# A change to a kernel

A Trainium2 kernel in Tile for eight cores. Each change is traced through the code before it is run; then its result is given, and at the end why.

## The inputs

From the reference program:

~~~python
kernel_name = 'mk_seq_postln_d1_jaxref_r8_28d2cb'
~~~

The reference program's inputs, by name, type and shape, before any split over the cores:

~~~text
L0_attn_x: bfloat16 [4, 1024, 128]
L0_attn_W_Q: bfloat16 [128, 128]
L0_attn_W_K: bfloat16 [128, 128]
L0_attn_W_V: bfloat16 [128, 128]
L0_attn_W_O: bfloat16 [128, 128]
L0_ffn_Wg: bfloat16 [128, 8]
L0_ffn_bg: bfloat16 [8]
L0_ffn_W1: bfloat16 [8, 128, 512]
L0_ffn_b1: bfloat16 [8, 512]
L0_ffn_W2: bfloat16 [8, 512, 128]
L0_ffn_b2: bfloat16 [8, 128]
~~~

## The kernel

This version passes the check below.

~~~python
import numpy as np
from contextlib import ExitStack
from concourse import bass, mybir
from concourse.masks import make_identity
BF = mybir.dt.bfloat16
F32 = mybir.dt.float32
A = mybir.AluOpType
F = mybir.ActivationFunctionType
AX = mybir.AxisListType
B, S, D, H, DK, E, HID = 4, 1024, 128, 16, 8, 8, 512
NQ = 512
SC = 1.0 / float(np.sqrt(8.0))
def input_shard_spec():
    return {"L0_attn_x": (("core_a", "core_b"), None, None)}
def _bf16(a):
    import ml_dtypes
    return np.ascontiguousarray(a.astype(np.float32)).astype(ml_dtypes.bfloat16)
def _tables():
    theta = 1.0 / 10000.0 ** (np.arange(0, DK, 2, dtype=np.float32) / DK)
    ang = np.arange(S, dtype=np.float32)[None, :] * theta.astype(np.float32)[:, None]
    cos, sin = np.cos(ang), np.sin(ang)
    cos8 = np.concatenate([cos, cos], 0)
    sin8 = np.concatenate([-sin, sin], 0)
    ktab = np.tile(np.concatenate([cos8, cos8, sin8, sin8], 0), (4, 1))
    qfull = np.tile(np.concatenate([cos8, sin8, cos8, sin8], 0), (4, 1))
    per = np.zeros((2, 128, NQ + 64), np.float32)
    rowid = np.zeros((2, 128, 4), np.float32)
    for p in range(2):
        q = np.arange(NQ)
        rows = 4 * (q // 2) + 2 * p + q % 2
        per[p, :, :256] = qfull[:, rows[:256]]
        per[p, :, 256:320] = rows[None, :64] >= np.arange(128)[:, None]
        per[p, :, 320:] = qfull[:, rows[256:]]
        rowid[p] = rows.reshape(4, 128).T
    return _bf16(ktab), _bf16(per), rowid
class K:
    pass
def kernel(tc, ins, outs):
    nc = tc.nc
    x = ins["L0_attn_x"]
    out = outs[0]
    ktab_np, per_np, rowid_np = _tables()
    ktab_d = nc.inline_tensor(ktab_np, name="ktab")
    per_d = nc.inline_tensor(per_np, name="pertab")
    rowid_d = nc.inline_tensor(rowid_np, name="rowidtab")
    st = ExitStack()
    with st:
        cp = st.enter_context(tc.sbuf_pool(name="const", bufs=1))
        wp = st.enter_context(tc.sbuf_pool(name="work", bufs=3))
        pa = st.enter_context(tc.psum_pool(name="pacc", bufs=2))
        att = ExitStack()
        pp = att.enter_context(tc.psum_pool(name="ps", bufs=3))
        cache = {}
        def acc_tile(shape, dt, name):
            return pa.tile(shape, dt, name=name, tag="acc")
        def ct(shape, dt, name):
            if name not in cache:
                cache[name] = cp.tile(shape, dt, name=name)
            return cache[name]
        ET = mybir.EngineType
        st.enter_context(tc.manual_schedule(engines={ET.PE, ET.DVE, ET.Activation}))
        par_pe = nc.tensor.partition_id() % 2
        wqk = cp.tile([128, 2, D], BF, name="wqk")
        xk = cp.tile([128, 8, D], BF, name="xk")
        xkv = x[0].rearrange("(t s) d -> s t d", s=128)
        nc.sync.dma_start(xk[:, 0:4, :], xkv[:, 0:4, :])
        nc.scalar.dma_start(wqk[:, 0, :], ins["L0_attn_W_Q"][:, :])
        nc.scalar.dma_start(wqk[:, 1, :], ins["L0_attn_W_K"][:, :])
        pid = nc.sync.partition_id()
        par = pid % 2
        ktab = cp.tile([128, S], BF, name="ktabs")
        per = cp.tile([128, NQ + 64], BF, name="per")
        nc.sync.dma_start(per[:, 0:320], per_d[bass.ds(par, 1), :, 0:320].rearrange("o a b -> (o a) b"))
        nc.scalar.dma_start(ktab[:, 0:512], ktab_d[:, 0:512])
        wv = cp.tile([128, D], BF, name="wv")
        nc.sync.dma_start(wv[:], ins["L0_attn_W_V"][:, :])
        nc.sync.dma_start(xk[:, 4:8, :], xkv[:, 4:8, :])
        nc.sync.dma_start(ktab[:, 512:1024], ktab_d[:, 512:1024])
        nc.sync.dma_start(per[:, 320:576], per_d[bass.ds(par, 1), :, 320:576].rearrange("o a b -> (o a) b"))
        wo = cp.tile([128, D], BF, name="wo")
        nc.sync.dma_start(wo[:], ins["L0_attn_W_O"][:, :])
        xq = cp.tile([128, 2, 2, D], BF, name="xq")
        xv = x[0].rearrange("(h k p m) d -> p k h (m d)", h=2, p=2, m=2)
        nc.sync.dma_start(xq[:].rearrange("k h m d -> k h (m d)"), xv[bass.ds(par, 1)].rearrange("o k h f -> (o k) h f"))
        rowid = cp.tile([128, 4], F32, name="rowid")
        nc.sync.dma_start(rowid[:], rowid_d[bass.ds(par, 1)].rearrange("o a b -> (o a) b"))
        wg = cp.tile([128, E], BF, name="wg")
        nc.sync.dma_start(wg[:], ins["L0_ffn_Wg"][:, :])
        wgr0 = cp.tile([128, E], BF, name="wgr0")
        nc.sync.dma_start(wgr0[:], ins["L0_ffn_Wg"][0:1, :].rearrange("a b -> (a b)").partition_broadcast(128))
        b2 = cp.tile([E, D], BF, name="b2")
        nc.sync.dma_start(b2[:], ins["L0_ffn_b2"][:, :])
        w1 = cp.tile([128, E, HID], BF, name="w1")
        nc.sync.dma_start(w1[:], ins["L0_ffn_W1"][:, :, :].rearrange("e f h -> f e h"))
        w1r0 = cp.tile([128, E, HID], BF, name="w1r0")
        nc.sync.dma_start(w1r0[:], ins["L0_ffn_W1"][:, 0, :].partition_broadcast(128))
        w2 = cp.tile([128, E, 4, D], BF, name="w2")
        nc.sync.dma_start(w2[:], ins["L0_ffn_W2"][:, :, :].rearrange("e (c h) f -> h e c f", h=128))
        ident = cp.tile([128, 128], BF, name="ident")
        make_identity(nc, ident[:])
        va = cp.tile([128, 8, H, 9], BF, name="va")
        nc.gpsimd.memset(va[:, :, :, 8], 1.0)
        odd_bufs = []
        for g in range(4):
            ob = cp.tile([128, 2, 4, 128], BF, name=f"odd{g}")
            nc.gpsimd.memset(ob[:, :, :, 0:64], 0.0)
            odd_bufs.append(ob)
        onec = cp.tile([128, 1], BF, name="onec")
        nc.gpsimd.memset(onec[:], 1.0)
        mhalf = cp.tile([128, 2], F32, name="mhalf")
        nc.gpsimd.memset(mhalf[:], -0.5)
        iot = cp.tile([128, 2, E], F32, name="iot")
        nc.gpsimd.iota(iot[:], pattern=[[0, 2], [1, E]], base=0, channel_multiplier=0, allow_small_or_imprecise_dtypes=True)
        mask = per[:, 256:320]
        x1h, x1l = [], []
        for part in range(2):
            th = cp.tile([128, 2, 128], BF, name=f"x1h{part}")
            nc.gpsimd.memset(th[:, :, 0:1], 1.0)
            tl = cp.tile([128, 2, 128], BF, name=f"x1l{part}")
            nc.gpsimd.memset(tl[:, :, 0:1], 0.0)
            x1h.append(th)
            x1l.append(tl)
        wgd = cp.tile([128, E], F32, name="wgd")
        wgh = cp.tile([128, E], BF, name="wgh")
        wgl = cp.tile([128, E], BF, name="wgl")
        nc.gpsimd.tensor_tensor(wgd[:], wg[:], wgr0[:], op=A.subtract)
        nc.gpsimd.tensor_copy(wgh[:], wgd[:])
        nc.gpsimd.tensor_tensor(wgl[:], wgd[:], wgh[:], op=A.subtract)
        nc.gpsimd.dma_start(wgh[0:1], ins["L0_ffn_bg"][:][None, :])
        pq = cp.tile([128, H, 2, 2, 8], BF, name="pq")
        pk = cp.tile([128, H, 2, 2, 8], BF, name="pk")
        idv = ident[:].rearrange("d (h e) -> d h e", e=8)
        wqp0 = cp.tile([128, 2, 128], BF, name="wqp0")
        wqpr = cp.tile([128, 2, 384], BF, name="wqpr")
        xT = cp.tile([128, S], BF, name="xT")
        wvT = cp.tile([128, 128], BF, name="wvT")
        woT = cp.tile([128, 128], BF, name="woT")
        q2 = cp.tile([128, 4, NQ], BF, name="q2")
        k2 = cp.tile([128, 4, S], BF, name="k2")
        xTq = xT[:].rearrange("d (k p m) -> d k p m", p=2, m=2)
        def build_perm(a, b):
            for r in range(2):
                nc.vector.tensor_copy(pq[:, a:b, r, 0, :], idv[:, a:b])
                nc.vector.tensor_copy(pq[:, a:b, r, 1, 0:4], idv[:, a:b, 4:8])
                nc.vector.tensor_copy(pq[:, a:b, r, 1, 4:8], idv[:, a:b, 0:4])
            for r in range(2):
                nc.vector.tensor_copy(pk[:, a:b, 0, r, :], idv[:, a:b])
                nc.vector.tensor_copy(pk[:, a:b, 1, r, 0:4], idv[:, a:b, 4:8])
                nc.vector.tensor_copy(pk[:, a:b, 1, r, 4:8], idv[:, a:b, 0:4])
        def pad_weights(ps, a, b, dst):
            for i, pm in enumerate((pq, pk)):
                nc.tensor.matmul(ps, lhsT=wqk[:, i, :], rhs=pm[:, a:b].rearrange("d h a b e -> d (h a b e)"), start=True, stop=True) if False else \
                    nc.tensor.matmul(ps[:, i, 0:32 * (b - a)], lhsT=wqk[:, i, :], rhs=pm[:, a:b].rearrange("d h a b e -> d (h a b e)"), start=True, stop=True)
            nc.scalar.copy(dst[:], ps[:, :, 0:32 * (b - a)])
        def xtrans(h):
            ps = acc_tile([128, 4, 128], BF, "xT_ps")
            for t in range(4):
                nc.tensor.transpose(ps[:, t, :], xk[:, 4 * h + t, :], ident[:])
            nc.vector.tensor_copy(xT[:, h * 512:(h + 1) * 512], ps[:].rearrange("d t s -> d (t s)"))
        def wtrans(dst, src, copy):
            ps = acc_tile([128, 128], BF, "wt_ps")
            nc.tensor.transpose(ps[:], src[:], ident[:])
            copy(dst[:], ps[:])
        def wpad(i, g):
            return wqp0[:, i, :] if g == 0 else wqpr[:, i, (g - 1) * 128:g * 128]
        def project(g, h):
            if g == 0 and h == 0:
                ps = pp.tile([128, 2, 512], F32, name="pj", tag="sc")
            def kk():
                pk_ = ps[:, 1, :] if g == 0 and h == 0 else acc_tile([128, 512], F32, "pjk")[:]
                nc.tensor.matmul(pk_, lhsT=wpad(1, g), rhs=xT[:, h * 512:(h + 1) * 512], start=True, stop=True)
                nc.vector.tensor_tensor(k2[:, g, h * 512:(h + 1) * 512], pk_, ktab[:, h * 512:(h + 1) * 512], op=A.mult)
            def qq():
                pq_ = ps[:, 0, 0:256] if g == 0 and h == 0 else acc_tile([128, 256], F32, "pjq")[:]
                nc.tensor.matmul(pq_.rearrange("p (k o m) -> p k o m", o=1, m=2), lhsT=wpad(0, g),
                                 rhs=xTq[:, 128 * h:128 * h + 128, bass.ds(par_pe, 1), :],
                                 start=True, stop=True)
                nc.vector.tensor_tensor(q2[:, g, h * 256:(h + 1) * 256], pq_, per[:, h * 320:h * 320 + 256], op=A.mult)
            if g == 0 and h == 0:
                qq()
                kk()
            else:
                kk()
                qq()
        def vproj(h, copy):
            ps = acc_tile([128, 4, 128], F32, "pv")
            for t in range(4):
                tt = 4 * h + t
                nc.tensor.matmul(ps[:, t, :], lhsT=xT[:, tt * 128:(tt + 1) * 128], rhs=wvT[:], start=True, stop=True)
            copy(va[:, 4 * h:4 * h + 4, :, 0:8], ps[:].rearrange("s t (h e) -> s t h e", e=8))
        o = cp.tile([128, 4, 128], BF, name="o")
        rz = cp.tile([128, 2, 2, H], F32, name="rz")
        class Acc:
            def __init__(self, part):
                self.t = None
                self.part = part
            def pv(self, lhsT, t, c, h):
                first = self.t is None
                if first:
                    self.t = acc_tile([128, 2, H, 9], F32, f"acc{self.part}")
                nc.tensor.matmul(self.t[:, c, h, :], lhsT=lhsT, rhs=va[:, t, h, :],
                                 start=first, stop=True, skip_group_check=True)
            def normalize(self):
                part = self.part
                nc.vector.reciprocal(rz[:, part], self.t[:, :, :, 8])
                nc.vector.tensor_tensor(o[:, 2 * part:2 * part + 2, :].rearrange("p c (j e) -> p c j e", e=8),
                                        self.t[:, :, :, 0:8],
                                        rz[:, part].unsqueeze(3).broadcast_to([128, 2, H, 8]), op=A.mult)
        def pair(acc, g, pieces, masked):
            base = 2 * acc.part
            sc = [pp.tile([128, 2, 512], F32, name="sc", tag="sc") for _ in range(2)]
            for (t, co, qo, n) in pieces:
                for j in range(4):
                    nc.tensor.matmul(sc[j // 2][:, j % 2, co:co + n],
                                     lhsT=k2[32 * j:32 * j + 32, g, t * 128:(t + 1) * 128],
                                     rhs=q2[32 * j:32 * j + 32, g, qo:qo + n],
                                     start=True, stop=True)
            res = []
            for jp in range(2):
                pt = wp.tile([128, 2, 512], BF, name="pt", bufs=6)
                nc.scalar.activation(pt[:], sc[jp][:], F.Exp, scale=SC)
                def msk(pt=pt):
                    v = pt[:].rearrange("p j (a b) -> p j a b", b=128)[:, :, 0:4:3, 0:64]
                    mv = mask.rearrange("p (a b c) -> p a b c", a=1, b=1).broadcast_to([128, 2, 2, 64])
                    nc.vector.tensor_tensor(v, v, mv, op=A.mult)
                def fin(pt=pt, jp=jp):
                    for (t, co, qo, n) in pieces:
                        for c in range(n // 128):
                            for jj in range(2):
                                acc.pv(pt[:, jj, co + c * 128:co + c * 128 + 128], t, qo // 128 + c - base, 4 * g + 2 * jp + jj)
                res.append((msk if masked else None, fin))
            return res
        def odd_pair(acc, gp):
            part = acc.part
            sc = [pp.tile([128, 2, 512], F32, name="sco", tag="sc") for _ in range(2)]
            for gg in range(2):
                for i in range(2):
                    t = 4 * part + 2 * i + 1
                    for j in range(4):
                        nc.tensor.matmul(sc[j // 2][:, j % 2, gg * 128 + 64 * i:gg * 128 + 64 * i + 64],
                                         lhsT=k2[32 * j:32 * j + 32, 2 * gp + gg, t * 128:(t + 1) * 128],
                                         rhs=q2[32 * j:32 * j + 32, 2 * gp + gg, 64 * t:64 * t + 64],
                                         start=True, stop=True)
            res = []
            for jp in range(2):
                pt = odd_bufs[2 * gp + jp]
                v = pt[:, :, :, 64:128]
                nc.scalar.activation(v, sc[jp][:, :, 0:256].rearrange("p j (i c) -> p j i c", i=4), F.Exp, scale=SC)
                def msk(v=v):
                    mv = mask.rearrange("p (a b c) -> p a b c", a=1, b=1).broadcast_to([128, 2, 4, 64])
                    nc.vector.tensor_tensor(v, v, mv, op=A.mult)
                def fin(pt=pt, jp=jp):
                    for gg in range(2):
                        for i in range(2):
                            for jj in range(2):
                                acc.pv(pt[:, jj, 2 * gg + i, :], 4 * part + 2 * i + 1, i, 4 * (2 * gp + gg) + 2 * jp + jj)
                res.append((msk, fin))
            return res
        UA = [(0, 0, 0, 256), (1, 256, 128, 128), (2, 384, 128, 128)]
        UB = [[(0, 0, 256, 256), (1, 256, 256, 256)],
              [(2, 0, 256, 256), (3, 256, 256, 256)],
              [(4, 0, 256, 256), (5, 256, 384, 128), (6, 384, 384, 128)]]
        masks, pvs_ = [], []
        def step(res):
            for m_, f_ in res:
                masks.append(m_)
                pvs_.append(f_)
        def drain(nm, npv):
            while len(masks) > nm:
                f = masks.pop(0)
                if f is not None:
                    f()
            while len(pvs_) > npv:
                pvs_.pop(0)()
        accA, accB = Acc(0), Acc(1)
        build_perm(0, 4)
        xtrans(0)
        pad_weights(acc_tile([128, 2, 128], F32, "wps0"), 0, 4, wqp0)
        build_perm(4, 16)
        project(0, 0)
        pad_weights(pp.tile([128, 2, 512], F32, name="wps", tag="sc"), 4, 16, wqpr)
        step(pair(accA, 0, UA, True))
        wtrans(wvT, wv, nc.vector.tensor_copy)
        project(1, 0)
        vproj(0, nc.vector.tensor_copy)
        drain(1, 3)
        step(pair(accA, 1, UA, True))
        project(2, 0)
        drain(1, 3)
        step(odd_pair(accA, 0))
        project(3, 0)
        drain(1, 3)
        step(pair(accA, 2, UA, True))
        xtrans(1)
        drain(1, 3)
        step(pair(accA, 3, UA, True))
        project(0, 1)
        drain(1, 3)
        step(odd_pair(accA, 1))
        vproj(1, nc.vector.tensor_copy)
        drain(1, 3)
        def prep_w1():
            nc.gpsimd.tensor_tensor(w1[:], w1[:], w1r0[:], op=A.subtract)
            nc.gpsimd.dma_start(w1[0:1], ins["L0_ffn_b1"][:, :][None, :, :])
        prep_w1()
        T = [K(), K()]
        def lnstats(src, nm):
            stt = ct([128, 2, 6], F32, f"st{nm}")
            mv = ct([128, 2, 2], F32, f"mv{nm}")
            rs = ct([128, 2], F32, f"rs{nm}")
            for m in range(2):
                nc.vector.bn_stats(stt[:, m, :], src[:, m, :])
            for m in range(2):
                nc.vector.bn_aggr(mv[:, m, :], stt[:, m, :])
            nc.vector.tensor_scalar(rs[:], mv[:, :, 1], 1e-5, None, op0=A.add)
            nc.gpsimd.tensor_tensor(rs[:], rs[:], mhalf[:], op=A.pow)
            return mv, rs
        def post(part):
            k = T[part]
            n = str(part)
            oT_ps = acc_tile([128, 2, 128], BF, "oT_ps")
            for c in range(2):
                nc.tensor.transpose(oT_ps[:, c, :], o[:, 2 * part + c, :], ident[:])
            oT = ct([128, 256], BF, "oT" + n)
            nc.vector.tensor_copy(oT[:], oT_ps[:].rearrange("p c q -> p (c q)"))
            yield
            oTv = oT[:].rearrange("e (k m) -> e m k", m=2)
            y_ps = acc_tile([128, 2, 128], F32, "y_ps")
            for m in range(2):
                nc.tensor.matmul(y_ps[:, m, :], lhsT=oTv[:, m, :], rhs=woT[:], start=True, stop=True)
            xr = ct([128, 2, 128], F32, "xr" + n)
            nc.vector.tensor_tensor(xr[:], y_ps[:], xq[:, part], op=A.add)
            mv, rs = lnstats(xr, "a" + n)
            yield
            xh, xl = x1h[part], x1l[part]
            for m in range(2):
                nc.vector.tensor_scalar(xh[:, m, 1:128], xr[:, m, 1:128], mv[:, m, 0:1], rs[:, m:m + 1], op0=A.subtract, op1=A.mult)
            yield
            xT_ps = acc_tile([128, 2, 2, 128], BF, "xlT_ps")
            for m in range(2):
                nc.tensor.transpose(xT_ps[:, 0, m, :], xh[:, m, :], ident[:])
            k.x1 = ct([128, 2, 128], F32, "x1" + n)
            for m in range(2):
                nc.vector.tensor_scalar(k.x1[:, m, :], xr[:, m, :], mv[:, m, 0:1], rs[:, m:m + 1], op0=A.subtract, op1=A.mult)
            nc.vector.tensor_tensor(xl[:, :, 1:128], k.x1[:, :, 1:128], xh[:, :, 1:128], op=A.subtract)
            yield
            for m in range(2):
                nc.tensor.transpose(xT_ps[:, 1, m, :], xl[:, m, :], ident[:])
            k.xf = ct([128, 2, 2, 128], BF, "xf" + n)
            nc.vector.tensor_copy(k.xf[:], xT_ps[:])
            yield
            lg_ps = acc_tile([128, 2, E], F32, "lg_ps")
            for m in range(2):
                nc.tensor.matmul(lg_ps[:, m, :], lhsT=k.xf[:, 0, m, :], rhs=wgh[:], start=True, stop=False)
                nc.tensor.matmul(lg_ps[:, m, :], lhsT=k.xf[:, 0, m, :], rhs=wgl[:], start=False, stop=False)
                nc.tensor.matmul(lg_ps[:, m, :], lhsT=k.xf[:, 1, m, :], rhs=wgh[:], start=False, stop=True)
            lg = ct([128, 2, E], F32, "lg" + n)
            nc.vector.tensor_copy(lg[:], lg_ps[:])
            mx = ct([128, 2, 8], F32, "mx" + n)
            ix = ct([128, 2, 8], mybir.dt.uint32, "ix" + n)
            for m in range(2):
                nc.vector.max(mx[:, m, :], lg[:, m, :])
            ex = ct([128, 2, E], F32, "exl" + n)
            th = ct([128, 2, E], F32, "th" + n)
            nc.vector.tensor_tensor(ex[:], lg[:], mx[:, :, 0:1].broadcast_to([128, 2, E]), op=A.subtract)
            nc.scalar.activation(th[:], ex[:], F.Tanh, scale=0.5)
            for m in range(2):
                nc.vector.max_index(ix[:, m, :], mx[:, m, :], lg[:, m, :])
            ixf = ct([128, 2, 2], F32, "ixf" + n)
            nc.vector.tensor_copy(ixf[:], ix[:, :, 0:2])
            yield
            m0 = ct([128, 2, E], F32, "m0" + n)
            m1 = ct([128, 2, E], F32, "m1" + n)
            nc.vector.tensor_tensor(m0[:], iot[:], ixf[:, :, 0:1].broadcast_to([128, 2, E]), op=A.is_equal)
            nc.vector.tensor_tensor(m1[:], iot[:], ixf[:, :, 1:2].broadcast_to([128, 2, E]), op=A.is_equal)
            nc.vector.tensor_tensor(m0[:], m0[:], m1[:], op=A.add)
            nc.vector.tensor_scalar(ex[:], th[:], -1.0, 1.0, op0=A.mult, op1=A.add)
            nc.vector.reciprocal(ex[:], ex[:])
            nc.vector.scalar_tensor_tensor(ex[:], th[:], 1.0, ex[:], op0=A.add, op1=A.mult)
            nc.vector.tensor_tensor(m0[:], m0[:], ex[:], op=A.mult)
            sm = ct([128, 2, 2], F32, "sm" + n)
            nc.vector.tensor_reduce(sm[:, 0, :], ex[:], op=A.add, axis=AX.X)
            nc.vector.tensor_reduce(sm[:, 1, :], m0[:], op=A.add, axis=AX.X)
            den = ct([128, 2], F32, "den" + n)
            nc.vector.scalar_tensor_tensor(den[:], sm[:, 0, :], 1e-8, sm[:, 1, :], op0=A.mult, op1=A.add)
            nc.vector.reciprocal(den[:], den[:])
            k.sel = ct([128, 2, E], F32, "sel" + n)
            nc.vector.tensor_tensor(k.sel[:], m0[:], den[:].unsqueeze(2).broadcast_to([128, 2, E]), op=A.mult)
            selb = ct([128, 2, E], BF, "selb" + n)
            nc.vector.tensor_copy(selb[:], k.sel[:])
            yield
            sT_ps = acc_tile([E, 2, 128], BF, "sT_ps")
            for m in range(2):
                nc.tensor.transpose(sT_ps[:, m, :], selb[:, m, :], ident[:])
            sT = ct([E, 2, 128], BF, "sT" + n)
            nc.vector.tensor_copy(sT[:], sT_ps[:])
            yield
            bb_ps = acc_tile([128, 2, 128], F32, "bb_ps")
            for m in range(2):
                nc.tensor.matmul(bb_ps[:, m, :], lhsT=sT[:, m, :], rhs=b2[:], start=True, stop=True)
            k.ac = ct([128, 2, 128], F32, "ac" + n)
            nc.vector.tensor_tensor(k.ac[:], bb_ps[:], k.x1[:], op=A.add)
        def run(gen, n=99):
            for _ in range(n):
                if next(gen, StopIteration) is StopIteration:
                    break
        post0 = post(0)
        np_ = 0
        for g in range(4):
            for ui, u in enumerate(UB):
                if np_ >= 5:
                    run(post0, 1)
                step(pair(accB, g, u, ui == 2))
                np_ += 1
                if np_ <= 3:
                    project(np_, 1)
                drain(1, 3)
                if np_ == 2:
                    accA.normalize()
                if np_ == 4:
                    wtrans(woT, wo, nc.vector.tensor_copy)
            if g % 2 == 1:
                step(odd_pair(accB, g // 2))
                drain(1, 3)
        run(post0)
        att.close()
        ph = st.enter_context(tc.psum_pool(name="phid", bufs=2, reuse_waits="tile"))
        every = cp.tile([128, 2, 8, 256], BF, name="every")
        ov = out[:, :, :].rearrange("b (h k p m) d -> h k b (p m d)", h=2, p=2, m=2)
        def wsl(w, e, c):
            if isinstance(e, int):
                return w[:, e, c, :] if w is w2 else w[:, e, c]
            v = w[:, bass.ds(e, 1)]
            return v[:, 0, c, :] if w is w2 else v[:, 0, c]
        def w1_mm(part, e, ps=None):
            xf2 = T[part].xf[:, 0].rearrange("f m k -> f (m k)")
            if ps is None:
                ps = ph.tile([128, 4, 256], F32, name="hps", tag="hps")
            for c in range(4):
                nc.tensor.matmul(ps[:, c, :], lhsT=wsl(w1, e, slice(c * 128, (c + 1) * 128)), rhs=xf2, start=True, stop=True)
            return ps
        def gelu(ps, hT=None):
            if hT is None:
                hT = wp.tile([128, 4, 256], BF, name="hT", bufs=4)
            nc.scalar.activation(hT[:], ps[:], F.Gelu_apprx_tanh)
            return hT
        def w2_mm(part, e, hT):
            k = T[part]
            yo = ph.tile([128, 2, 128], F32, name="yo", tag="yo")
            for m in range(2):
                for c in range(4):
                    nc.tensor.matmul(yo[:, m, :], lhsT=hT[:, c, m * 128:(m + 1) * 128], rhs=wsl(w2, e, c), start=(c == 0), stop=(c == 3))
            for m in range(2):
                nc.vector.scalar_tensor_tensor(k.ac[:, m, :], yo[:, m, :], (k.sel[:, m, e:e + 1] if isinstance(e, int) else k.sel[:, m, bass.ds(e, 1)]), k.ac[:, m, :], op0=A.mult, op1=A.add)
        def finish(part):
            fin = cp.tile([128, 2, 128], BF, name=f"fin{part}")
            src = T[part].ac
            mv, rs = lnstats(src, f"b{part}")
            for m in range(2):
                nc.vector.tensor_scalar(fin[:, m, :], src[:, m, :], mv[:, m, 0:1], rs[:, m:m + 1], op0=A.subtract, op1=A.mult)
            with tc.collective(replica_groups=[list(range(8))], shared_outs=[every[:, part]], sems=1) as cc:
                (recv,) = cc.sems
                cc.remote_dma_broadcast_einops(every[:, part], fin[:].rearrange("p m d -> p (m d)"), remote_sem=recv, repeat="R p f -> S p R f")
                cc.wait_inc(recv, 16, acquire=[every[:, part]])
            nc.sync.dma_start(ov[part], every[:, part].rearrange("k (b p) f -> k b (p f)", p=2))
        def slow_attention():
            kid = ct([128, S], F32, "kid")
            nc.gpsimd.iota(kid[:], pattern=[[1, S]], base=0, channel_multiplier=0, allow_small_or_imprecise_dtypes=True)
            k2x = ct([32, H, S], BF, "k2x")
            q2x = ct([32, H, NQ], BF, "q2x")
            k2v = k2x[:].rearrange("r (g j) s -> r g j s", j=4)
            q2v = q2x[:].rearrange("r (g j) s -> r g j s", j=4)
            for j in range(4):
                nc.sync.dma_start(k2v[:, :, j, :], k2[32 * j:32 * j + 32, :, :])
                nc.sync.dma_start(q2v[:, :, j, :], q2[32 * j:32 * j + 32, :, :])
            mb = ct([128, S], F32, "mb")
            ssb = ct([128, S], F32, "ssb")
            pb = ct([128, S], BF, "pb")
            ptb = ct([128, 8, 128], BF, "ptb")
            vh = ct([128, 8, 9], BF, "vh")
            nm = ct([128, 1], F32, "nm")
            rr = ct([128, 1], F32, "rr")
            with tc.For_i(0, H, 1) as h:
                nc.vector.tensor_copy(vh[:], va[:, :, bass.ds(h, 1), :].rearrange("p t o e -> p t (o e)"))
                with tc.For_i(0, 4, 1) as c:
                    nc.vector.tensor_scalar(mb[:], kid[:], rowid[:, bass.ds(c, 1)], -3.0e38, op0=A.is_gt, op1=A.mult)
                    for k0 in range(0, S, 512):
                        sps = acc_tile([128, 512], F32, "s_ps")
                        nc.tensor.matmul(sps[:], lhsT=q2x[:, bass.ds(h, 1), bass.ds(c * 128, 128)].rearrange("r o q -> r (o q)"),
                                         rhs=k2x[:, bass.ds(h, 1), k0:k0 + 512].rearrange("r o q -> r (o q)"), start=True, stop=True)
                        nc.vector.tensor_tensor(ssb[:, k0:k0 + 512], sps[:], mb[:, k0:k0 + 512], op=A.add)
                    nc.vector.tensor_reduce(nm[:], ssb[:], op=A.max, axis=AX.X)
                    nc.vector.tensor_scalar(nm[:], nm[:], -SC, None, op0=A.mult)
                    nc.scalar.activation(pb[:], ssb[:], F.Exp, bias=nm[:], scale=SC)
                    tps = acc_tile([128, 8, 128], BF, "t_ps")
                    for t in range(8):
                        nc.tensor.transpose(tps[:, t, :], pb[:, t * 128:(t + 1) * 128], ident[:])
                    nc.vector.tensor_copy(ptb[:], tps[:])
                    pvs = acc_tile([128, 9], F32, "pv_ps")
                    for t in range(8):
                        nc.tensor.matmul(pvs[:], lhsT=ptb[:, t, :], rhs=vh[:, t, :], start=(t == 0), stop=(t == 7))
                    nc.vector.reciprocal(rr[:], pvs[:, 8:9])
                    nc.vector.tensor_scalar(o[:, bass.ds(c, 1), bass.ds(8 * h, 8)].rearrange("p o e -> p (o e)"), pvs[:, 0:8], rr[:], None, op0=A.mult)
        flag = cp.tile([1, 1], mybir.dt.int32, name="flag")
        def check_flag():
            rzf = rz[:].rearrange("p a c h -> p (a c h)")
            ok1 = cp.tile([128, 64], BF, name="ok1")
            ok2 = cp.tile([128, 64], BF, name="ok2")
            nc.vector.tensor_scalar(ok1[:], rzf, 1e-30, None, op0=A.is_ge)
            nc.vector.scalar_tensor_tensor(ok2[:], rzf, 1e20, ok1[:], op0=A.is_le, op1=A.mult)
            yield
            cps = acc_tile([1, 64], F32, "cnt_ps")
            nc.tensor.matmul(cps[:], lhsT=onec[:], rhs=ok2[:], start=True, stop=True)
            cf = cp.tile([1, 1], F32, name="cntf")
            nc.vector.tensor_reduce(cf[:], cps[:], op=A.add, axis=AX.X)
            nc.vector.tensor_copy(flag[:], cf[:])
        hp, hT = {}, {}
        def expert_step(part, e, n=E):
            k = (part, e)
            hT[k] = gelu(hp[k])
            nxt = (part, e + 1) if e + 1 < E else (part + 1, 0)
            if nxt[0] < 2:
                hp[nxt] = w1_mm(*nxt)
            prv = (part, e - 1) if e > 0 else (part - 1, E - 1)
            if prv[0] >= 0:
                w2_mm(prv[0], prv[1], hT[prv])
        hp[0, 0] = w1_mm(0, 0)
        drain(0, 0)
        accB.normalize()
        hT[0, 0] = gelu(hp[0, 0])
        hp[0, 1] = w1_mm(0, 1)
        chk = check_flag()
        run(chk, 1)
        post1 = post(1)
        run(post1, 1)
        for e in range(1, E):
            expert_step(0, e)
            run(chk, 1)
            run(post1, 1)
        run(post1)
        count = nc.values_load(flag[:], engines=[ET.PE, ET.DVE, ET.Activation, ET.Pool, ET.SP], min_val=0, max_val=8192)
        expert_step(1, 0)
        with tc.If(count < 8192):
            slow_attention()
            run(post(0))
            run(post(1))
            scratch = ph.tile([128, 4, 256], F32, name="hps", tag="hps")
            hx = wp.tile([128, 4, 256], BF, name="hT", bufs=4)
            with tc.For_i(0, E, 1) as e:
                w1_mm(0, e, scratch)
                gelu(scratch, hx)
                w2_mm(0, e, hx)
            w1_mm(1, 0, scratch)
            gelu(scratch, hT[1, 0])
            w1_mm(1, 1, hp[1, 1])
        finish(0)
        for e in range(1, E):
            expert_step(1, e)
        w2_mm(1, E - 1, hT[1, E - 1])
        finish(1)
~~~

## The check

Each version is built for the chip and then run in the instruction-level simulator with its race detector on. The run must end, and the outputs must be finite and agree with the reference within bounds. A version can fail by a data race, a semaphore race, a deadlock, NaN or inf, wrong values, a read of memory that it has not written, or a refusal by the build. The simulator fills memory that was never written with NaN and refuses most reads of bytes that still belong to an earlier tile. Tile gives a tile its slot at its first write; tiles of one tag take their slots in the order in which the code first writes them, while other ready work may be reordered; a deadlock over slots is found when the kernel is built. The race detector takes semaphore waits and drains, with what follows from them, as order. Queue order serves between TensorE's matmuls and transposes, except in the row-tile case below; on another engine it does not order a compute instruction's write after an earlier compute instruction's read, whatever the distance. It also counts as data races, when nothing orders them, two engines on one PSUM bank and 32-partition quadrant, reads included; two matmuls from different row tiles of one tiling mode into one bank and quadrant; and two Pool instructions in which different Q7 cores both read or both write the same 16 partitions, the cores being counted from each operand's start partition. A wait on an engine's compute instruction covers its earlier compute instructions. Most reads of SBUF or PSUM bytes last written under another tensor's name are refused, padding included.

## Change 1, to the kernel above

~~~diff
--- before.py
+++ after.py
@@ -59,6 +59,10 @@
             return cache[name]
         ET = mybir.EngineType
         st.enter_context(tc.manual_schedule(engines={ET.PE, ET.DVE, ET.Activation}))
+        zt = cp.tile([128, 2], BF, name="zt")
+        nc.vector.memset(zt[:], 0.0)
+        zp = acc_tile([2, 2], F32, "zp")
+        nc.tensor.matmul(zp[:], lhsT=zt[:], rhs=zt[:], start=True, stop=True)
         par_pe = nc.tensor.partition_id() % 2
         wqk = cp.tile([128, 2, D], BF, name="wqk")
         xk = cp.tile([128, 8, D], BF, name="xk")
@@ -98,6 +102,19 @@
         nc.sync.dma_start(w2[:], ins["L0_ffn_W2"][:, :, :].rearrange("e (c h) f -> h e c f", h=128))
         ident = cp.tile([128, 128], BF, name="ident")
         make_identity(nc, ident[:])
+        pq = cp.tile([128, H, 2, 2, 8], BF, name="pq")
+        pk = cp.tile([128, H, 2, 2, 8], BF, name="pk")
+        idv = ident[:].rearrange("d (h e) -> d h e", e=8)
+        def build_perm(eng, a, b):
+            for r in range(2):
+                eng.tensor_copy(pq[:, a:b, r, 0, :], idv[:, a:b])
+                eng.tensor_copy(pq[:, a:b, r, 1, 0:4], idv[:, a:b, 4:8])
+                eng.tensor_copy(pq[:, a:b, r, 1, 4:8], idv[:, a:b, 0:4])
+            for r in range(2):
+                eng.tensor_copy(pk[:, a:b, 0, r, :], idv[:, a:b])
+                eng.tensor_copy(pk[:, a:b, 1, r, 0:4], idv[:, a:b, 4:8])
+                eng.tensor_copy(pk[:, a:b, 1, r, 4:8], idv[:, a:b, 0:4])
+        build_perm(nc.gpsimd, 4, 16)
         va = cp.tile([128, 8, H, 9], BF, name="va")
         nc.gpsimd.memset(va[:, :, :, 8], 1.0)
         odd_bufs = []
@@ -127,9 +144,6 @@
         nc.gpsimd.tensor_copy(wgh[:], wgd[:])
         nc.gpsimd.tensor_tensor(wgl[:], wgd[:], wgh[:], op=A.subtract)
         nc.gpsimd.dma_start(wgh[0:1], ins["L0_ffn_bg"][:][None, :])
-        pq = cp.tile([128, H, 2, 2, 8], BF, name="pq")
-        pk = cp.tile([128, H, 2, 2, 8], BF, name="pk")
-        idv = ident[:].rearrange("d (h e) -> d h e", e=8)
         wqp0 = cp.tile([128, 2, 128], BF, name="wqp0")
         wqpr = cp.tile([128, 2, 384], BF, name="wqpr")
         xT = cp.tile([128, S], BF, name="xT")
@@ -138,15 +152,6 @@
         q2 = cp.tile([128, 4, NQ], BF, name="q2")
         k2 = cp.tile([128, 4, S], BF, name="k2")
         xTq = xT[:].rearrange("d (k p m) -> d k p m", p=2, m=2)
-        def build_perm(a, b):
-            for r in range(2):
-                nc.vector.tensor_copy(pq[:, a:b, r, 0, :], idv[:, a:b])
-                nc.vector.tensor_copy(pq[:, a:b, r, 1, 0:4], idv[:, a:b, 4:8])
-                nc.vector.tensor_copy(pq[:, a:b, r, 1, 4:8], idv[:, a:b, 0:4])
-            for r in range(2):
-                nc.vector.tensor_copy(pk[:, a:b, 0, r, :], idv[:, a:b])
-                nc.vector.tensor_copy(pk[:, a:b, 1, r, 0:4], idv[:, a:b, 4:8])
-                nc.vector.tensor_copy(pk[:, a:b, 1, r, 4:8], idv[:, a:b, 0:4])
         def pad_weights(ps, a, b, dst):
             for i, pm in enumerate((pq, pk)):
                 nc.tensor.matmul(ps, lhsT=wqk[:, i, :], rhs=pm[:, a:b].rearrange("d h a b e -> d (h a b e)"), start=True, stop=True) if False else \
@@ -163,25 +168,24 @@
             copy(dst[:], ps[:])
         def wpad(i, g):
             return wqp0[:, i, :] if g == 0 else wqpr[:, i, (g - 1) * 128:g * 128]
-        def project(g, h):
-            if g == 0 and h == 0:
-                ps = pp.tile([128, 2, 512], F32, name="pj", tag="sc")
-            def kk():
-                pk_ = ps[:, 1, :] if g == 0 and h == 0 else acc_tile([128, 512], F32, "pjk")[:]
-                nc.tensor.matmul(pk_, lhsT=wpad(1, g), rhs=xT[:, h * 512:(h + 1) * 512], start=True, stop=True)
-                nc.vector.tensor_tensor(k2[:, g, h * 512:(h + 1) * 512], pk_, ktab[:, h * 512:(h + 1) * 512], op=A.mult)
-            def qq():
-                pq_ = ps[:, 0, 0:256] if g == 0 and h == 0 else acc_tile([128, 256], F32, "pjq")[:]
-                nc.tensor.matmul(pq_.rearrange("p (k o m) -> p k o m", o=1, m=2), lhsT=wpad(0, g),
-                                 rhs=xTq[:, 128 * h:128 * h + 128, bass.ds(par_pe, 1), :],
-                                 start=True, stop=True)
-                nc.vector.tensor_tensor(q2[:, g, h * 256:(h + 1) * 256], pq_, per[:, h * 320:h * 320 + 256], op=A.mult)
-            if g == 0 and h == 0:
-                qq()
-                kk()
-            else:
-                kk()
-                qq()
+        def project_big(g, h):
+            ps = pp.tile([128, 2, 512], F32, name="pj", tag="sc")
+            nc.tensor.matmul(ps[:, 0, 0:256].rearrange("p (k o m) -> p k o m", o=1, m=2), lhsT=wpad(0, g),
+                             rhs=xTq[:, 128 * h:128 * h + 128, bass.ds(par_pe, 1), :],
+                             start=True, stop=True)
+            nc.tensor.matmul(ps[:, 1, :], lhsT=wpad(1, g), rhs=xT[:, h * 512:(h + 1) * 512], start=True, stop=True)
+            nc.vector.tensor_tensor(q2[:, g, h * 256:(h + 1) * 256], ps[:, 0, 0:256], per[:, h * 320:h * 320 + 256], op=A.mult)
+            nc.vector.tensor_tensor(k2[:, g, h * 512:(h + 1) * 512], ps[:, 1, :], ktab[:, h * 512:(h + 1) * 512], op=A.mult)
+        def project_k(g, h):
+            pk_ = acc_tile([128, 512], F32, "pjk")
+            nc.tensor.matmul(pk_[:], lhsT=wpad(1, g), rhs=xT[:, h * 512:(h + 1) * 512], start=True, stop=True)
+            nc.vector.tensor_tensor(k2[:, g, h * 512:(h + 1) * 512], pk_[:], ktab[:, h * 512:(h + 1) * 512], op=A.mult)
+        def project_q(g, h):
+            pq_ = acc_tile([128, 256], F32, "pjq")
+            nc.tensor.matmul(pq_[:].rearrange("p (k o m) -> p k o m", o=1, m=2), lhsT=wpad(0, g),
+                             rhs=xTq[:, 128 * h:128 * h + 128, bass.ds(par_pe, 1), :],
+                             start=True, stop=True)
+            nc.vector.tensor_tensor(q2[:, g, h * 256:(h + 1) * 256], pq_[:], per[:, h * 320:h * 320 + 256], op=A.mult)
         def vproj(h, copy):
             ps = acc_tile([128, 4, 128], F32, "pv")
             for t in range(4):
@@ -206,11 +210,14 @@
                 nc.vector.tensor_tensor(o[:, 2 * part:2 * part + 2, :].rearrange("p c (j e) -> p c j e", e=8),
                                         self.t[:, :, :, 0:8],
                                         rz[:, part].unsqueeze(3).broadcast_to([128, 2, H, 8]), op=A.mult)
-        def pair(acc, g, pieces, masked):
+        def pair(acc, g, pieces, masked, seq=False):
             base = 2 * acc.part
             sc = [pp.tile([128, 2, 512], F32, name="sc", tag="sc") for _ in range(2)]
-            for (t, co, qo, n) in pieces:
-                for j in range(4):
+            order = [(p, j) for p in pieces for j in range(4)]
+            if seq:
+                order = [(p, 2 * jp + jj) for jp in range(2) for p in pieces for jj in range(2)]
+            for (t, co, qo, n), j in order:
+                if True:
                     nc.tensor.matmul(sc[j // 2][:, j % 2, co:co + n],
                                      lhsT=k2[32 * j:32 * j + 32, g, t * 128:(t + 1) * 128],
                                      rhs=q2[32 * j:32 * j + 32, g, qo:qo + n],
@@ -273,32 +280,34 @@
             while len(pvs_) > npv:
                 pvs_.pop(0)()
         accA, accB = Acc(0), Acc(1)
-        build_perm(0, 4)
+        build_perm(nc.vector, 0, 4)
         xtrans(0)
         pad_weights(acc_tile([128, 2, 128], F32, "wps0"), 0, 4, wqp0)
-        build_perm(4, 16)
-        project(0, 0)
+        project_big(0, 0)
         pad_weights(pp.tile([128, 2, 512], F32, name="wps", tag="sc"), 4, 16, wqpr)
         step(pair(accA, 0, UA, True))
         wtrans(wvT, wv, nc.vector.tensor_copy)
-        project(1, 0)
+        project_big(1, 0)
         vproj(0, nc.vector.tensor_copy)
+        drain(1, 99)
+        step(pair(accA, 1, UA, True, seq=True))
+        project_k(2, 0)
         drain(1, 3)
-        step(pair(accA, 1, UA, True))
-        project(2, 0)
+        project_q(2, 0)
+        step(odd_pair(accA, 0))
         drain(1, 3)
-        step(odd_pair(accA, 0))
-        project(3, 0)
+        project_k(3, 0)
+        step(pair(accA, 2, UA, True))
         drain(1, 3)
-        step(pair(accA, 2, UA, True))
+        project_q(3, 0)
         xtrans(1)
+        step(pair(accA, 3, UA, True))
+        project_k(0, 1)
         drain(1, 3)
-        step(pair(accA, 3, UA, True))
-        project(0, 1)
+        project_q(0, 1)
+        step(odd_pair(accA, 1))
         drain(1, 3)
-        step(odd_pair(accA, 1))
         vproj(1, nc.vector.tensor_copy)
-        drain(1, 3)
         def prep_w1():
             nc.gpsimd.tensor_tensor(w1[:], w1[:], w1r0[:], op=A.subtract)
             nc.gpsimd.dma_start(w1[0:1], ins["L0_ffn_b1"][:, :][None, :, :])
@@ -332,22 +341,25 @@
             nc.vector.tensor_tensor(xr[:], y_ps[:], xq[:, part], op=A.add)
             mv, rs = lnstats(xr, "a" + n)
             yield
+            yield
             xh, xl = x1h[part], x1l[part]
             for m in range(2):
                 nc.vector.tensor_scalar(xh[:, m, 1:128], xr[:, m, 1:128], mv[:, m, 0:1], rs[:, m:m + 1], op0=A.subtract, op1=A.mult)
             yield
-            xT_ps = acc_tile([128, 2, 2, 128], BF, "xlT_ps")
+            xT_ps = acc_tile([128, 1, 2, 128], BF, "xlT_ps")
+            k.xf = ct([128, 2, 2, 128], BF, "xf" + n)
             for m in range(2):
                 nc.tensor.transpose(xT_ps[:, 0, m, :], xh[:, m, :], ident[:])
+            nc.vector.tensor_copy(k.xf[:, 0], xT_ps[:, 0])
             k.x1 = ct([128, 2, 128], F32, "x1" + n)
             for m in range(2):
                 nc.vector.tensor_scalar(k.x1[:, m, :], xr[:, m, :], mv[:, m, 0:1], rs[:, m:m + 1], op0=A.subtract, op1=A.mult)
             nc.vector.tensor_tensor(xl[:, :, 1:128], k.x1[:, :, 1:128], xh[:, :, 1:128], op=A.subtract)
             yield
-            for m in range(2):
-                nc.tensor.transpose(xT_ps[:, 1, m, :], xl[:, m, :], ident[:])
-            k.xf = ct([128, 2, 2, 128], BF, "xf" + n)
-            nc.vector.tensor_copy(k.xf[:], xT_ps[:])
+            xL_ps = acc_tile([128, 2, 128], BF, "xL_ps")
+            for m in range(2):
+                nc.tensor.transpose(xL_ps[:, m, :], xl[:, m, :], ident[:])
+            nc.vector.tensor_copy(k.xf[:, 1], xL_ps[:])
             yield
             lg_ps = acc_tile([128, 2, E], F32, "lg_ps")
             for m in range(2):
@@ -368,12 +380,12 @@
                 nc.vector.max_index(ix[:, m, :], mx[:, m, :], lg[:, m, :])
             ixf = ct([128, 2, 2], F32, "ixf" + n)
             nc.vector.tensor_copy(ixf[:], ix[:, :, 0:2])
-            yield
             m0 = ct([128, 2, E], F32, "m0" + n)
             m1 = ct([128, 2, E], F32, "m1" + n)
             nc.vector.tensor_tensor(m0[:], iot[:], ixf[:, :, 0:1].broadcast_to([128, 2, E]), op=A.is_equal)
             nc.vector.tensor_tensor(m1[:], iot[:], ixf[:, :, 1:2].broadcast_to([128, 2, E]), op=A.is_equal)
             nc.vector.tensor_tensor(m0[:], m0[:], m1[:], op=A.add)
+            yield
             nc.vector.tensor_scalar(ex[:], th[:], -1.0, 1.0, op0=A.mult, op1=A.add)
             nc.vector.reciprocal(ex[:], ex[:])
             nc.vector.scalar_tensor_tensor(ex[:], th[:], 1.0, ex[:], op0=A.add, op1=A.mult)
@@ -405,23 +417,22 @@
                 if next(gen, StopIteration) is StopIteration:
                     break
         post0 = post(0)
-        np_ = 0
-        for g in range(4):
-            for ui, u in enumerate(UB):
-                if np_ >= 5:
-                    run(post0, 1)
-                step(pair(accB, g, u, ui == 2))
-                np_ += 1
-                if np_ <= 3:
-                    project(np_, 1)
-                drain(1, 3)
-                if np_ == 2:
-                    accA.normalize()
-                if np_ == 4:
-                    wtrans(woT, wo, nc.vector.tensor_copy)
-            if g % 2 == 1:
-                step(odd_pair(accB, g // 2))
-                drain(1, 3)
+        seq_b = [(0, 0), (0, 1), (0, 2), (1, 0), (1, 1), (1, 2), ("odd", 0), (2, 0), (2, 1), (2, 2), (3, 2), ("odd", 1), (3, 0), (3, 1)]
+        for i, (g, ui) in enumerate(seq_b):
+            last = i == len(seq_b) - 1
+            step(odd_pair(accB, ui) if g == "odd" else pair(accB, g, UB[ui], ui == 2))
+            if i < 3:
+                project_k(i + 1, 1)
+            drain(1, 1 if i == 0 else 3)
+            if i < 3:
+                project_q(i + 1, 1)
+            if i == 1:
+                drain(1, 2)
+                accA.normalize()
+            if i == 3:
+                wtrans(woT, wo, nc.vector.tensor_copy)
+            if i >= 4:
+                run(post0, 1)
         run(post0)
         att.close()
         ph = st.enter_context(tc.psum_pool(name="phid", bufs=2, reuse_waits="tile"))
@@ -441,7 +452,7 @@
             return ps
         def gelu(ps, hT=None):
             if hT is None:
-                hT = wp.tile([128, 4, 256], BF, name="hT", bufs=4)
+                hT = wp.tile([128, 4, 256], BF, name="hT", bufs=5)
             nc.scalar.activation(hT[:], ps[:], F.Gelu_apprx_tanh)
             return hT
         def w2_mm(part, e, hT):
@@ -530,31 +541,37 @@
         hT[0, 0] = gelu(hp[0, 0])
         hp[0, 1] = w1_mm(0, 1)
         chk = check_flag()
-        run(chk, 1)
         post1 = post(1)
         run(post1, 1)
+        run(chk, 1)
         for e in range(1, E):
             expert_step(0, e)
+            run(post1, 1)
             run(chk, 1)
-            run(post1, 1)
+            if e == 4:
+                count = nc.values_load(flag[:], engines=[ET.PE, ET.DVE, ET.Activation, ET.Pool, ET.SP], min_val=0, max_val=8192)
+        expert_step(1, 0)
+        run(post1, 1)
+        hT[1, 1] = gelu(hp[1, 1])
+        hp[1, 2] = w1_mm(1, 2)
         run(post1)
-        count = nc.values_load(flag[:], engines=[ET.PE, ET.DVE, ET.Activation, ET.Pool, ET.SP], min_val=0, max_val=8192)
-        expert_step(1, 0)
         with tc.If(count < 8192):
             slow_attention()
             run(post(0))
             run(post(1))
             scratch = ph.tile([128, 4, 256], F32, name="hps", tag="hps")
-            hx = wp.tile([128, 4, 256], BF, name="hT", bufs=4)
+            hx = wp.tile([128, 4, 256], BF, name="hT", bufs=5)
             with tc.For_i(0, E, 1) as e:
                 w1_mm(0, e, scratch)
                 gelu(scratch, hx)
                 w2_mm(0, e, hx)
-            w1_mm(1, 0, scratch)
-            gelu(scratch, hT[1, 0])
-            w1_mm(1, 1, hp[1, 1])
+            for e in range(2):
+                w1_mm(1, e, scratch)
+                gelu(scratch, hT[1, e])
+            w1_mm(1, 2, hp[1, 2])
+        w2_mm(1, 0, hT[1, 0])
         finish(0)
-        for e in range(1, E):
+        for e in range(2, E):
             expert_step(1, e)
         w2_mm(1, E - 1, hT[1, E - 1])
         finish(1)
~~~

### Trace

1. The diff, hunk by hunk.
 - Hunk 1: new `zt` in SBUF, a DVE memset, and a matmul into `zp`, PSUM tag "acc".
 - Hunks 2 to 4: `pq`, `pk`, `idv` and `build_perm` move up; heads 4 to 16 are built on Pool.
 - Hunk 5: `project` splits into `project_big` (tag "sc"), `project_k` and `project_q` (tag "acc").
 - Hunk 6: `pair` gains `seq`, another order of score matmuls.
 - Hunk 7: the A phase is reordered, with `drain(1, 99)` and the final drain moved before `vproj(1)`.
 - Hunks 8 to 10: `post` gains one yield and moves another; `xT_ps` is halved and `xL_ps` added (tag "acc").
 - Hunk 11: the B phase becomes `seq_b`, with `drain(1, 1 if i == 0 else 3)`, projections on both sides of it, and normalize at i == 1.
 - Hunks 12 and 13: `hT` has 5 buffers; the flag is loaded at e == 4; two gelus of part 1 come before the `If`.

2. `zp`. `nc.vector.memset(zt[:], 0.0)` writes all of `zt` before the matmul reads it. The output is [2, 2] in an fp32 PSUM tile, legal for TensorE. `zp` is never read, so its slot is free after that one matmul. Does it leave has_written bits that spoil a later group? The Trainium skill's PSUM page says a first matmul clears the bits of the whole bank over the quadrants it writes. The later accumulator starts with `start=first` and 128 output rows, so all four quadrants are cleared. Closed.

3. `build_perm(nc.gpsimd, 4, 16)`. Operands are SBUF bf16, legal on Pool. `ident` is written by `make_identity` above it. Every operand starts at partition 0 and covers 128, so core k touches partitions 16k to 16k+15 in each copy, with no crossing of cores. DVE writes heads 0:4, Pool heads 4:16: disjoint bytes with `h` outermost. The reader `pad_weights(..., 4, 16, wqpr)` is a cross-engine dependency of the same tiles, which Tile tracks. Closed.

4. "sc" slots, three of two banks each: pj(0,0), wps, pair 0's two tiles, pj(1,0) and pair 1's two tiles take them in that order. Each earlier reader (the DVE multiplies, `nc.scalar.copy`, the Exps) is emitted before the next taker. With `seq=True` the order is sc[0] whole, then sc[1]; the same set of (piece, j) is covered. Six banks plus two "acc" banks make the eight of PSUM. No cycle over "sc".

5. A phase, reads against writes. Pair 2 reads `k2[:, 2]` and `q2[:, 2]`, from `project_k(2, 0)` and `project_q(2, 0)` above it. Pair 3 comes after `project_q(3, 0)`. `odd_pair(accA, 0)` needs groups 0 and 1 with t = 1, 3, in the first halves, present. `project_k(0, 1)` follows `xtrans(1)`. Data is in place.

6. The queue of PV closures, by count. Each `step` adds 2.
 - Pair 0: 2; `drain(1, 99)` pops none.
 - Pair 1: 4; `drain(1, 3)` pops 1, leaving 3. This pop gives accA its "acc" slot.
 - odd 0, pair 2, pair 3, odd 1: each 5, drained to 3.
 At the end of phase A 3 remain, all accA: pair 3 jp1, odd 1 jp0, odd 1 jp1. `vproj(1)` adds none. Masks stay ahead: one is left, always the newest.
 Until here accA holds one "acc" slot and each of pjk, pjq, xT_ps and pv passes through the other, its DVE reader emitted right after its matmuls.

7. B phase, i = 0. `step(pair(accB, 0, UB[0], False))` makes 5 closures. `project_k(1, 1)` uses the free "acc" slot, and its DVE multiply frees it. Then `drain(1, 1 if i == 0 else 3)` pops until 1 is left: 5 − 1 = 4 pops. Three are accA's; the fourth is accB's jp0. In `Acc.pv`, `self.t is None`, so `self.t = acc_tile([128, 2, H, 9], F32, ...)` and its first matmul takes the second "acc" slot.
 The pool is `tc.psum_pool(name="pacc", bufs=2)`. Now accA and accB hold both slots.

8. What comes next at i = 0? `if i < 3: project_q(i + 1, 1)`, which is `project_q(1, 1)`: `pq_ = acc_tile([128, 256], F32, "pjq")` and a matmul that writes it first. It needs a third "acc" slot. Can either holder be released earlier?
 - accA's last accessors are the two reads of `self.t` in `accA.normalize()`, emitted only at i == 1, after `project_k(2, 1)` and `project_q(2, 1)`.
 - accB's last accessors are in `accB.normalize()`, far later.

9. Could normalize run ahead of the blocked matmul? Its input matmuls, all of accA's, are already emitted in front of `project_q(1, 1)` on PE, so its data would be ready. But it is a DVE instruction, and `tc.manual_schedule(engines={ET.PE, ET.DVE, ET.Activation})` covers DVE. In code order DVE has first `nc.vector.tensor_tensor(q2[:, g, ...], pq_[:], ...)` of `project_q(1, 1)`, which reads the tile that has no slot. The cycle is: pjq matmul waits for accA's release; that waits for normalize; normalize sits behind the q2 multiply on DVE; the multiply waits for the pjq matmul.

10. Check against the passing code. There, at np_ = 1 `drain(1, 3)` pops two accA closures. At np_ = 2 `project(2, 1)` comes before the drain, which pops the last accA closure and accB's first, and `accA.normalize()` follows at once. No "acc" tile is asked for between accB's first write and normalize. The change puts three (pjq, then pjk and pjq of i = 1) into that gap. The count holds and the cycle is real.

11. Remaining places. `post`: run five writes `k.xf[:, 0]`; `w1_mm(1, 0)` is emitted at e = 7 after seven runs of post1, so it is written. `xT_ps` and `xL_ps` are each read in the segment that writes them, so one "acc" slot beside accB is enough. `woT` is written at i = 3, post0 starts at i = 4. The two `chk` segments are done by e = 1, before the flag load at e = 4. In the `If`, scratch can take the "hps" slot of hp[1, 1], read by its gelu, beside the live hp[1, 2]. `w2_mm(1, 0)` follows `run(post1)`, so `sel` exists. Nothing further.

12. Weighing. The only fault found is the slot cycle over tag "acc", fixed by counts and independent of timing. It rests on the manual order of DVE being the code's order. Slot deadlocks are found when the kernel is built, so it is met before any value or race. The forecast is a deadlock at `project_q(1, 1)`.

Verdict before the run: it deadlocks (chance of passing: 6 in 100).

### Result

The version deadlocked.

~~~text
concourse.bass_interp.DeadlockException: Deadlock detected!
Tile pjq_531 (needed by I-532, InstMatmult from kernel.py::185) is waiting for a slot of tag 'acc' of pool 'pacc' (bufs=2); all of that tag's slots are held by acc0_294, acc1_522.
If the tiles on a line above must be live at the same time, raise bufs= for their tag or give some of them another tag.
Core 0, ins I-533, InstTensorTensor from kernel.py::188 deadlocked waiting for instruction I-532, InstMatmult from kernel.py::185 to complete in instruction I-533
Core 0, ins I-536, InstMatmult from kernel.py::221 deadlocked waiting for instruction I-532, InstMatmult from kernel.py::185 to start in instruction I-536
Core 0, ins I-537, InstMatmult from kernel.py::221 deadlocked waiting for instruction I-536, InstMatmult from kernel.py::221 to start in instruction I-537
Core 0, ins I-538, InstMatmult from kernel.py::221 deadlocked waiting for instruction I-537, InstMatmult from kernel.py::221 to start in instruction I-538
Core 0, ins I-540, InstMatmult from kernel.py::221 deadlocked waiting for instruction I-539, InstMatmult from kernels/ti
~~~

## Trying a fix

Steps 7 to 9 found this: acc0_294 and acc1_522 are accA and accB, pjq_531 is the tile of `project_q(1, 1)`, I-532 its matmul and I-533 the q2 multiply that blocks `accA.normalize()`. The repair is to emit normalize before that projection.

~~~diff
--- before.py
+++ after.py
@@ -425,9 +425,10 @@
                 project_k(i + 1, 1)
             drain(1, 1 if i == 0 else 3)
+            if i == 0:
+                accA.normalize()
             if i < 3:
                 project_q(i + 1, 1)
             if i == 1:
                 drain(1, 2)
-                accA.normalize()
             if i == 3:
                 wtrans(woT, wo, nc.vector.tensor_copy)
~~~

The drain at i == 0 pops all three remaining accA closures, so normalize then has complete sums and frees accA's slot before pjq asks. Its inputs precede pjq on PE, and the q2 multiply now follows it on DVE. From there accB holds one slot and short-lived tiles pass through the other. No tile is added. The remaining risk is a fault hidden later, chiefly around the early flag load and the `If`; the recount found none. Chance of passing: 86 in 100.

The patched version passed the check.

The pass confirms that the slot cycle is gone and that no later fault showed in the check; the patched version was not run on a chip. The patch cures the fault and keeps the deeper drain, moving only normalize. What it gives up is the change's later place for normalize: `project_q(1, 1)` now waits until normalize has read accA. The same move covers the two projections of i == 1. No run tested any hunk alone.

## Why change 1 failed

The rule is that a tile keeps its slot until its last accessor, and an engine under `tc.manual_schedule` keeps code order. So once the two accumulators hold both slots of the tag, neither the old accumulator's last reader nor its matmuls may stand, on their engines, behind an instruction that waits for another tile of that tag.

The older order was safe because accB's first closure and `accA.normalize()` lay in one trip, with no "acc" tile between them. The patched version restores that property one trip earlier: both come at i == 0, ahead of `project_q(1, 1)`.

On a chip. The build stops while the instructions are being ordered, so no program exists and nothing reaches a chip.

The trace in hindsight. Steps 7 to 9 decided it: four pops, accB taking the second slot, then the third request in front of normalize.

Step 1 misnumbers the hunks. It says "Hunks 8 to 10: `post`" and "Hunk 11: the B phase becomes `seq_b`"; the diff has twelve hunks, `post` being 8 and 9, `seq_b` 10, and the `hT` and flag edits 11 and 12. Nothing rests on it.

Step 12 left one condition, that DVE keeps code order. The deadlock fits it, and the patched version passes once normalize stands ahead of the q2 multiply. That run also met no second fault in the rest of the change.

To carry over. When a schedule change deepens a drain of queued closures under in-order engines, count the pops until the next accumulator takes its first slot. If the accumulators then hold all slots of the tag, check that no further tile of it is requested before the old accumulator's last reader is emitted.
